# A change to a kernel

A Trainium2 kernel in Tile for eight cores. Each change is traced through the code before it is run; then its result is given, and at the end why.

## The inputs

From the reference program:

~~~python
kernel_name = 'mk_vit_tower_postln_d1_tok_img512_r4_fbab72'
~~~

The reference program's inputs, by name, type and shape, before any split over the cores:

~~~text
x: bfloat16 [64, 84, 84, 3]
L0_tok_conv_w: bfloat16 [16, 16, 15, 128]
L0_tok_conv_b: bfloat16 [128]
L0_tok_gamma: bfloat16 [128]
L0_tok_beta: bfloat16 [128]
L0_tok_dense_w: bfloat16 [128, 128]
L0_tok_dense_b: bfloat16 [128]
L0_attn_K1_w: bfloat16 [128, 128]
L0_attn_K1_b: bfloat16 [128]
L0_attn_Q1_w: bfloat16 [128, 128]
L0_attn_K2_w: bfloat16 [128, 128]
L0_attn_K2_b: bfloat16 [128]
L0_attn_Q2_w: bfloat16 [128, 128]
L0_attn_V_w: bfloat16 [128, 128]
L0_attn_lambda_q1: bfloat16 [8, 1]
L0_attn_lambda_k1: bfloat16 [8, 1]
L0_attn_lambda_q2: bfloat16 [8, 1]
L0_attn_lambda_k2: bfloat16 [8, 1]
L0_attn_gn_w: bfloat16 [128]
L0_attn_gn_b: bfloat16 [128]
L0_attn_out_w: bfloat16 [128, 128]
L0_attn_out_b: bfloat16 [128]
L0_ffn_gfc1_w: bfloat16 [128, 128]
L0_ffn_gfc1_b: bfloat16 [128]
L0_ffn_gfc2_w: bfloat16 [8, 128]
L0_ffn_gfc2_b: bfloat16 [8]
L0_ffn_W1: bfloat16 [512, 128]
L0_ffn_b1: bfloat16 [512]
L0_ffn_W2: bfloat16 [128, 512]
L0_ffn_b2: bfloat16 [128]
L0_ffn_ln_g: bfloat16 [128]
L0_ffn_ln_b: bfloat16 [128]
L0_ffn_tv_W1: bfloat16 [8, 512, 128]
L0_ffn_tv_b1: bfloat16 [8, 512]
L0_ffn_tv_W2: bfloat16 [8, 128, 512]
L0_ffn_tv_b2: bfloat16 [8, 128]
L0_ffn_tv_ln_g: bfloat16 [8, 128]
L0_ffn_tv_ln_b: bfloat16 [8, 128]
~~~

## The kernel

This version passes the check below. Lines that stand in the diff are not repeated here, as marked.

~~~python
# ... lines 1 to 3 stand in the diff
from concourse.replica_groups import logical_to_physical_core_id
from concourse.kernels.custom_comms.operand import get_peer_info
BF = mybir.dt.bfloat16
F32 = mybir.dt.float32
ACT = mybir.ActivationFunctionType
ALU = mybir.AluOpType
AX = mybir.AxisListType
def input_shard_spec():
    c8 = ("core_a", "core_b", "hbm")
    return {"x": (c8, None, None, None), "L0_ffn_tv_W1": (c8, None, None), "L0_ffn_tv_W2": (c8, None, None)}
def _t(h):
    return h[tuple(slice(None) for _ in h.shape)]
def _d(h, offset, dims):
    return bass.AP(_t(h).tensor, offset, [list(d) for d in dims])
def kernel(tc, ins, outs):
    nc = tc.nc
    I = lambda n: ins[n]
    out = outs[0]
    with tc.sbuf_pool(name="sb", bufs=1) as sb, tc.psum_pool(name="ps", bufs=1) as ps:
        ncnt = [0]
        def S(shape, dt, name):
            return sb.tile(shape, dt, name=name)
        def PB(bank, shape, dt, name):
            ncnt[0] += 1
            return ps.tile(shape, dt, name=f"{name}_{ncnt[0]}", offset=2048 * bank)
        nc.scalar.preload_act_table_set("natural_log_exp_and_others")
        xt = S([40, 5 + 18 * 252], BF, "xt")
        nc.vector.memset(xt[0:8, 0:257], 0.0)
        onesq = S([128, 512], BF, "onesq")
        nc.vector.memset(onesq[:], 1.0)
        wc = S([128, 2, 5, 384], BF, "wc")
        nc.sync.dma_start(out=xt[8:40, 2:4541], in_=_d(I("x"), 15 * 252 - 3, [[4032, 4], [21168, 8], [1, 4539]]))
        nc.sync.dma_start(out=xt[0:8, 257:4541], in_=_d(I("x"), 0, [[21168, 8], [1, 4284]]))
        for h in range(2):
            nc.sync.dma_start(
                out=wc[:, h, :, :],
                in_=_d(I("L0_tok_conv_w"), h * 128 * 1920, [[1920, 128], [1, 1920]]),
            )
        xq = S([40, 2, 18, 54], BF, "xq")
        xqc = S([40, 3 * 972 + 64], BF, "xqc")
        nc.vector.memset(xqc[:, 2916:2980], 0.0)
        wrm = PB(7, [128, 512], F32, "wrm")
        for i in range(8):
            nc.tensor.matmul(wrm[:], onesq[:, 0:128], onesq[:], start=True, stop=True)
        ident = S([128, 128], BF, "ident")
        nc.gpsimd.memset(ident[:], 1.0)
        nc.gpsimd.affine_select(out=ident[:], in_=ident[:], compare_op=ALU.is_equal, fill=0.0, base=0,
                                pattern=[[-1, 128]], channel_multiplier=1)
        PBASE = 56
        pm = S([128, 336], BF, "pm")
        nc.vector.memset(pm[:], 0.0)
        nc.vector.tensor_copy(
            pm[:, PBASE:PBASE + 144].rearrange("p (a b) -> p a b", a=8)[:, :, 0:16],
            ident[:].rearrange("p (a b) -> p a b", a=8),
        )
        vec = S([8, 128], BF, "vec")
        for i, n in enumerate(["L0_tok_dense_b", "L0_attn_out_b", "L0_tok_conv_b", "L0_tok_gamma", "L0_tok_beta",
                               "L0_attn_gn_w", "L0_attn_gn_b", "L0_ffn_gfc1_b"]):
            nc.gpsimd.dma_start(out=vec[i:i + 1, :], in_=_d(I(n), 0, [[128, 1], [1, 128]]))
        wn = S([128, 8, 128], BF, "wn")
        wnames = ["L0_attn_Q1_w", "L0_attn_Q2_w", "L0_attn_K1_w", "L0_attn_K2_w", "L0_attn_V_w", "L0_attn_out_w", "L0_ffn_gfc1_w"]
        dw = S([128, 128], BF, "dw")
        nc.sync.dma_start(out=dw[:], in_=_t(I("L0_tok_dense_w")))
        for i, n in enumerate(wnames):
            nc.sync.dma_start(out=wn[:, i, :], in_=_t(I(n)))
        nc.sync.dma_start(out=wn[0:8, 7, :], in_=_t(I("L0_ffn_gfc2_w")))
        w1n = S([128, 2, 4, 128], BF, "w1n")
        w2n = S([128, 2, 512], BF, "w2n")
        nc.sync.dma_start(out=w1n[:, 0, :, :], in_=_d(I("L0_ffn_tv_W1"), 0, [[512, 128], [1, 512]]))
        nc.sync.dma_start(out=w2n[:, 0, :], in_=_d(I("L0_ffn_tv_W2"), 0, [[512, 128], [1, 512]]))
        nc.sync.dma_start(out=w1n[:, 1, :, :], in_=_d(I("L0_ffn_W1"), 0, [[512, 128], [1, 512]]))
        nc.sync.dma_start(out=w2n[:, 1, :], in_=_t(I("L0_ffn_W2")))
        cen = S([128, 128], BF, "cen")
        nc.gpsimd.tensor_scalar_add(cen[:], ident[:], -1.0 / 128.0)
        kbrow = S([1, 8, 2, 16], BF, "kbrow")
        for m, n in enumerate(["L0_attn_K1_b", "L0_attn_K2_b"]):
            nc.gpsimd.dma_start(out=kbrow[:, :, m, :], in_=_d(I(n), 0, [[128, 1], [16, 8], [1, 16]]))
        lamr = S([1, 4, 8], BF, "lamr")
        for i, n in enumerate(["L0_attn_lambda_q1", "L0_attn_lambda_q2", "L0_attn_lambda_k1", "L0_attn_lambda_k2"]):
            nc.gpsimd.dma_start(out=lamr[:, i, :], in_=_d(I(n), 0, [[8, 1], [1, 8]]))
        tvb1 = S([8, 512], BF, "tvb1")
        tvb2 = S([9, 128], BF, "tvb2")
        b1r = S([1, 512], BF, "b1r")
        gb2c = S([8, 1], BF, "gb2c")
        gb2r = S([1, 8], BF, "gb2r")
        lnt = S([9, 2, 128], BF, "lnt")
        nc.gpsimd.dma_start(out=gb2r[:], in_=_d(I("L0_ffn_gfc2_b"), 0, [[8, 1], [1, 8]]))
        nc.gpsimd.dma_start(out=gb2c[:], in_=_d(I("L0_ffn_gfc2_b"), 0, [[1, 8], [1, 1]]))
        nc.sync.dma_start(out=tvb1[:], in_=_t(I("L0_ffn_tv_b1")))
        nc.sync.dma_start(out=b1r[:], in_=_d(I("L0_ffn_b1"), 0, [[512, 1], [1, 512]]))
        nc.sync.dma_start(out=tvb2[0:8, :], in_=_t(I("L0_ffn_tv_b2")))
        nc.sync.dma_start(out=tvb2[8:9, :], in_=_d(I("L0_ffn_b2"), 0, [[128, 1], [1, 128]]))
        for i, (a, b) in enumerate([("L0_ffn_tv_ln_g", "L0_ffn_ln_g"), ("L0_ffn_tv_ln_b", "L0_ffn_ln_b")]):
            nc.sync.dma_start(out=lnt[0:8, i, :], in_=_t(I(a)))
            nc.sync.dma_start(out=lnt[8:9, i, :], in_=_d(I(b), 0, [[128, 1], [1, 128]]))
        mrow = S([1, 2, 8, 2, 8], BF, "mrow")
        nc.gpsimd.memset(mrow[:], 0.0)
        mv_ = mrow[:].rearrange("p m a b c -> p m (a b c)").rearrange("p m (a t d) -> p m a t d", a=4, t=2)
        for m in range(2):
            nc.gpsimd.memset(mv_[:, m, :, m, :], 1.0)
        zt = S([128, 8, 32], BF, "zt")
# ... lines 105 to 111 stand in the diff
        for T in range(2):
            nc.gpsimd.memset(at[T][:], 0.0)
        hones = S([128, 64], BF, "hones")
        nc.gpsimd.memset(hones[:], 0.0)
        for a in range(4):
            nc.gpsimd.memset(hones[32 * a:32 * a + 32, 16 * a:16 * a + 16], 1.0)
        gmat = S([128, 128], F32, "gmat")
        nc.gpsimd.memset(gmat[:], 0.0)
        for g in range(4):
            nc.gpsimd.memset(gmat[32 * g:32 * g + 32, 32 * g:32 * g + 32], 1.0 / 800.0)
# ... lines 122 to 133 stand in the diff
        nc.gpsimd.memset(onef[:], 1.0)
        xb = xt[:].ap[0][0]
        for j in range(2):
            nc.vector.tensor_copy(xq[:, j], bass.AP(xt[:].tensor, 2 + 48 * j, [[xb, 40], [252, 18], [1, 54]]))
            if j == 0:
                nc.vector.memset(xq[:, 0, :, 0:3], 0.0)
        for j in (3, 4, 2):
            d_ = xqc[:, (j - 2) * 972:(j - 1) * 972].rearrange("p (c r x) -> p c r x", c=3, r=18)
            s_ = bass.AP(xt[:].tensor, 2 + 48 * j, [[xb, 40], [1, 3], [252, 18], [3, 18]])
            if j == 2:
                nc.vector.tensor_copy(d_, s_)
            else:
                nc.scalar.activation(d_, s_, ACT.Copy)
        xk = S([126, 3, 3, 200], BF, "xk")
        xkf = xk[:].rearrange("p g c t -> p (g c) t")
        xp = PB(0, [128, 2, 1024], BF, "xp")
        GR = [7, 7, 4]
        def xtr(j, t):
            g, c = divmod(t, 3)
            n = GR[g]
            m = 18 * n
            if j < 2:
                src = bass.AP(xq[:].tensor, j * 972 + g * 378 + c, [[xq[:].ap[0][0], 40], [3, m]])
            else:
                m = 128
                src = xqc[:, (j - 2) * 972 + c * 324 + g * 126:(j - 2) * 972 + c * 324 + g * 126 + 128]
            bk, tt = (0, t) if t < 5 else (1, t - 5)
            nc.tensor.transpose(xp[0:m, bk, tt * 200 + j * 40:tt * 200 + j * 40 + 40], src, ident[0:40, 0:40])
        we = S([128, 3, 384], BF, "we")
        SH = [(0, 0), (0, -1), (0, 1), (-1, 0), (1, 0)]
        fp = [PB(4 + g, [128, 384], F32, "fp") for g in range(3)]
        M = [128, 128, 72]
        folds = [(hf, g, i) for hf, g in [(0, 0), (0, 1), (1, 1), (1, 2)] for i in range(5)]
        def fold(hf, g, i):
            a, b = SH[i]
            off = PBASE + (7 * g - 8 * hf - 1 - a) * 18 - 1 - b
            nc.tensor.matmul(fp[g][0:M[g], :], pm[:, off:off + M[g]],
                             bass.AP(wc[:].tensor, hf * 1920 + i * 384, [[wc[:].ap[0][0], 128], [1, 384]]),
                             start=(i == 0 and (hf == 0 or g == 2)), stop=(i == 4 and (hf == 1 or g == 0)))
        for j in (0, 1, 3, 2, 4):
            for t in range(9):
                xtr(j, t)
        for f in folds:
            fold(*f)
        nc.vector.tensor_copy(xkf[:, 0:5, :], xp[0:126, 0, 0:1000].rearrange("p (t c) -> p t c", t=5))
        nc.scalar.activation(xkf[:, 5:6, :], xp[0:126, 1, 0:200].rearrange("p (t c) -> p t c", t=1), ACT.Copy)
        nc.scalar.activation(we[:, 0, :], fp[0][:], ACT.Copy)
# ... lines 181 to 262 stand in the diff
            K = [126, 126, 72][g]
            nc.tensor.matmul(yp[:], we[0:K, g, c * 128:c * 128 + 128], xk[0:K, g, c, :], start=(t == 0), stop=(t == 8))
        yb = S([128, 8, 25], BF, "yb")
        ypv = yp[:].rearrange("p (j i b) -> p b i j", j=5, i=5)
        ybv = yb[:].rearrange("p b (i j) -> p b i j", i=5)
        nc.vector.tensor_scalar_add(ybv, ypv, cf[:, 2:3])
        yc = PB(4, [128, 200], F32, "yc")
        nc.tensor.matmul(yc[:], cen[:], yb[:].rearrange("p b s -> p (b s)"), start=True, stop=True)
        sq = S([128, 200], BF, "sq")
        nc.scalar.activation(sq[:], yc[:], ACT.Square)
        vp = PB(5, [128, 200], F32, "vp")
        nc.tensor.matmul(vp[:], onesq[:, 0:128], sq[:], start=True, stop=True)
        rs1 = S([128, 200], F32, "rs1")
        nc.scalar.activation(rs1[:], vp[:], ACT.Ln, bias=epst[:, 0:1], scale=1.0 / 128.0)
# ... lines 277 to 295 stand in the diff
                b = T * 4 + i4
                for hg in range(2):
# ... lines 298 to 304 stand in the diff
            mx = S([128, 4, 4, 1], F32, f"mx{T}")
# ... lines 306 to 340 stand in the diff
            rS = S([128, 2, 4, 25], F32, f"rS{T}")
            nc.scalar.activation(rS[:], op[:, 1, :, :, 0:25], ACT.Ln)
# ... lines 343 to 510 stand in the diff
~~~

## The check

Each version is built for the chip and then run in the instruction-level simulator with its race detector on. The run must end, and the outputs must be finite and agree with the reference within bounds. A version can fail by a data race, a semaphore race, a deadlock, NaN or inf, wrong values, a read of memory that it has not written, or a refusal by the build. The simulator fills memory that was never written with NaN and refuses most reads of bytes that still belong to an earlier tile. Tile gives a tile its slot at its first write; tiles of one tag take their slots in the order in which the code first writes them, while other ready work may be reordered; a deadlock over slots is found when the kernel is built.

## Change 1, to the kernel above

~~~diff
--- before.py
+++ after.py
@@ -1,3 +1,4 @@
+import contextlib
 import concourse.bass as bass
 from concourse import mybir
 from concourse.libnrt import PhysicalAddress
@@ -105,7 +106,7 @@
         nc.gpsimd.memset(zt[:], 0.0)
         qt = S([128, 2, 8, 32], BF, "qt")
         nc.gpsimd.memset(qt[:], 0.0)
-        kbd = S([128, 2, 8, 2, 25], BF, "kbd")
+        kbd = S([128, 2, 2, 224], BF, "kbd")
         vbd = S([128, 8, 2, 4, 16], BF, "vbd")
         nc.gpsimd.memset(vbd[:], 0.0)
         at = [S([128, 2, 2, 4, 32], BF, f"at{T}") for T in range(2)]
@@ -122,12 +123,12 @@
         epst = S([128, 2], F32, "epst")
         nc.vector.memset(epst[:, 0:1], 1e-3)
         nc.vector.memset(epst[:, 1:2], 1e-5)
-        gx = S([9, 2, 25, 4], BF, "gx")
+        gx = S([9, 25, 8], BF, "gx")
         nc.gpsimd.memset(gx[:], 1.0)
-        coef = S([9, 100], F32, "coef")
+        coef = S([9, 104], F32, "coef")
         nc.gpsimd.memset(coef[:], 0.03)
         nc.gpsimd.affine_select(out=coef[:], in_=coef[:], compare_op=ALU.is_ge, fill=1.0 - 8 * 0.03, base=7,
-                                pattern=[[0, 100]], channel_multiplier=-1)
+                                pattern=[[0, 104]], channel_multiplier=-1)
         lnf = S([9, 2, 128], F32, "lnf")
         nc.gpsimd.tensor_copy(lnf[:], lnt[:])
         onef = S([1, 128], F32, "onef")
@@ -181,82 +182,15 @@
         nc.scalar.activation(xkf[0:72, 6:9, :], xp[0:72, 1, 200:800].rearrange("p (t c) -> p t c", t=3), ACT.Copy)
         nc.vector.tensor_copy(we[:, 1, :], fp[1][:])
         nc.scalar.activation(we[0:72, 2, :], fp[2][0:72, :], ACT.Copy)
+        def after(*ins):
+            es = contextlib.ExitStack()
+            for i in ins:
+                es.enter_context(tc.issue_after(i.ins))
+            return es
         cp = PB(3, [128, 512], F32, "cp")
-        wp = PB(2, [128, 8, 128], BF, "wp")
-        for i in range(5):
-            nc.tensor.transpose(wp[:, i, :], wn[:, i, :], ident[:])
-        wqk = S([128, 2, 8, 2, 16], BF, "wqk")
-        for u in range(2):
-            nc.vector.tensor_copy(wqk[:, u].rearrange("p h m d -> p m h d"), wp[:, 2 * u:2 * u + 2, :].rearrange("p m (h d) -> p m h d", h=8))
-        dwp = PB(0, [128, 128], BF, "dwp")
-        nc.tensor.transpose(dwp[:], dw[:], ident[:])
-        dwT = S([128, 128], BF, "dwT")
-        nc.scalar.activation(dwT[:], dwp[:], ACT.Copy)
         nc.tensor.matmul(cp[:, 272:280], vec[:], ident[0:8, 0:8], start=True, stop=True)
-        colb = S([128, 8], BF, "colb")
-        nc.scalar.activation(colb[:], cp[:, 272:280], ACT.Copy)
         cf = S([128, 8], F32, "cf")
         nc.vector.tensor_copy(cf[:], cp[:, 272:280])
-        wcp = PB(1, [128, 512], F32, "wcp")
-        nc.tensor.matmul(wcp[:], dwT[:], wqk[:].rearrange("p u h m d -> p (u h m d)"), start=True, stop=True)
-        wcq = S([128, 2, 2, 128], BF, "wcq")
-        nc.scalar.activation(wcq[:].rearrange("p u g d -> p (u g d)"), wcp[:], ACT.Copy, scale=cf[:, 3:4])
-        wd = S([128, 128], BF, "wd")
-        nc.gpsimd.tensor_scalar_mul(wd[:], dw[:], cf[:, 3:4])
-        nc.tensor.matmul(cp[:, 290:291], dw[:], colb[:, 4:5], start=True, stop=True)
-        zb = S([128, 1], F32, "zb")
-        nc.vector.tensor_add(zb[:], cp[:, 290:291], cf[:, 0:1])
-        zbb = S([128, 1], BF, "zbb")
-        nc.vector.tensor_add(zbb[:], cp[:, 290:291], cf[:, 0:1])
-        for g in range(2):
-            w_ = wqk[:].rearrange("p u h m d -> p (u h m d)")
-            nc.tensor.matmul(cp[:, 284 + g:285 + g], w_[:, g * 128:g * 128 + 128], zbb[:], start=True, stop=True)
-            nc.tensor.matmul(cp[:, 286 + g:287 + g], w_[:, 256 + g * 128:384 + g * 128], zbb[:], start=True, stop=False)
-            nc.tensor.matmul(cp[:, 286 + g:287 + g], kbrow[:].rearrange("p h m d -> p (h m d)")[:, g * 128:g * 128 + 128], onesq[0:1, 0:1], start=False, stop=True)
-        for m in range(2):
-            nc.tensor.matmul(cp[:, 288 + m:289 + m], mrow[:, m].rearrange("p a b c -> p (a b c)"), onesq[0:1, 0:1], start=True, stop=True)
-        qkc = S([128, 6], F32, "qkc")
-        nc.vector.tensor_copy(qkc[:], cp[:, 284:290])
-        kbm = S([128, 2], F32, "kbm")
-        nc.vector.tensor_scalar_mul(kbm[:], qkc[:, 4:6], qkc[:, 3:4])
-        def late_prep():
-            for i in range(6, 7):
-                nc.tensor.transpose(wp[:, i, :], wn[:, i, :], ident[:])
-            nc.tensor.transpose(wp[:, 7, 0:8], wn[0:8, 7, :], ident[0:8, 0:8])
-            nc.tensor.transpose(wp[:, 5, :], wn[:, 5, :], ident[:])
-            wrest = S([128, 392], BF, "wrest")
-            nc.scalar.activation(wrest[:], wp[:].rearrange("p i d -> p (i d)")[:, 512:904], ACT.Copy)
-            wo = wrest[:, 128:256]
-            nc.tensor.matmul(cp[:, 0:128], dwT[:], cen[:], start=True, stop=True)
-            nc.tensor.matmul(cp[:, 128:256], wn[:, 5, :], cen[:], start=True, stop=True)
-            wdC = S([128, 128], BF, "wdC")
-            nc.scalar.activation(wdC[:], cp[:, 0:128], ACT.Copy, scale=cf[:, 3:4])
-            wosC = S([128, 128], BF, "wosC")
-            nc.scalar.activation(wosC[:], cp[:, 128:256], ACT.Copy, scale=cf[:, 5:6])
-            nc.tensor.matmul(cp[:, 291:292], wo, colb[:, 6:7], start=True, stop=True)
-            c1 = S([128, 1], F32, "c1")
-            nc.vector.tensor_add(c1[:], cp[:, 291:292], cf[:, 1:2])
-            c2 = S([128, 1], BF, "c2")
-            nc.vector.tensor_add(c2[:], c1[:], zb[:])
-            nc.tensor.matmul(cp[:, 292:293], cen[:], c2[:], start=True, stop=True)
-            for ft in range(4):
-                nc.tensor.matmul(cp[:, 280 + ft:281 + ft], b1r[:].rearrange("p (f t) -> p t f", t=4)[:, ft, :], onesq[0:1, 0:1], start=True, stop=True)
-            lmul = S([1, 2, 8], F32, "lmul")
-            nc.gpsimd.tensor_mul(lmul[:], lamr[:, 0:2, :], lamr[:, 2:4, :])
-            lexp = S([1, 2, 8], F32, "lexp")
-            nc.scalar.activation(lexp[:], lmul[:], ACT.Exp)
-            lneg = S([1, 8, 1], F32, "lneg")
-            nc.gpsimd.tensor_sub(lneg[:, :, 0], lexp[:, 1, :], lexp[:, 0, :])
-            nc.gpsimd.tensor_scalar_add(lneg[:], lneg[:], -0.2)
-            l16 = S([1, 8, 16], F32, "l16")
-            nc.gpsimd.tensor_copy(l16[:], lneg[:].to_broadcast([1, 8, 16]))
-            nc.tensor.matmul(cp[:, 293:294], l16[:].rearrange("p a b -> p (a b)"), onef[:, 0:1], start=True, stop=True)
-            nc.tensor.matmul(cp[:, 294:302], onesq[0:1, 0:128], gb2r[:], start=True, stop=True)
-            lc = S([128, 22], F32, "lc")
-            nc.vector.tensor_copy(lc[:], cp[:, 280:302])
-            gb2f = S([8, 1], F32, "gb2f")
-            nc.gpsimd.tensor_copy(gb2f[:], gb2c[:])
-            return wrest, wdC, wosC, lc, gb2f
         yp = PB(7, [128, 200], F32, "yp")
         for t in range(9):
             g, c = divmod(t, 3)
@@ -277,19 +211,69 @@
         nc.scalar.activation(rs1[:], rs1[:], ACT.Exp, scale=-0.5)
         yn = S([128, 200], BF, "yn")
         nc.vector.tensor_mul(yn[:], yc[:], rs1[:])
+        wp = PB(2, [128, 8, 128], BF, "wp")
+        for i in range(4):
+            nc.tensor.transpose(wp[:, i, :], wn[:, i, :], ident[:])
+        dwp = PB(0, [128, 128], BF, "dwp")
+        nc.tensor.transpose(dwp[:], dw[:], ident[:])
+        wqk = S([128, 2, 8, 2, 16], BF, "wqk")
+        for u in range(2):
+            nc.vector.tensor_copy(wqk[:, u].rearrange("p h m d -> p m h d"), wp[:, 2 * u:2 * u + 2, :].rearrange("p m (h d) -> p m h d", h=8))
+        dwT = S([128, 128], BF, "dwT")
+        nc.scalar.activation(dwT[:], dwp[:], ACT.Copy)
+        colb = S([128, 8], BF, "colb")
+        nc.scalar.activation(colb[:], cp[:, 272:280], ACT.Copy)
+        wcp = PB(1, [128, 512], F32, "wcp")
+        nc.tensor.matmul(wcp[:], dwT[:], wqk[:].rearrange("p u h m d -> p (u h m d)"), start=True, stop=True)
+        wcq = S([128, 2, 2, 128], BF, "wcq")
+        nc.scalar.activation(wcq[:, 0].rearrange("p g d -> p (g d)"), wcp[:, 0:256], ACT.Copy, scale=cf[:, 3:4])
+        nc.vector.tensor_scalar_mul(wcq[:, 1].rearrange("p g d -> p (g d)"), wcp[:, 256:512], cf[:, 3:4])
+        wd = S([128, 128], BF, "wd")
+        nc.gpsimd.tensor_scalar_mul(wd[:], dw[:], cf[:, 3:4])
+        nc.tensor.matmul(cp[:, 290:291], dw[:], colb[:, 4:5], start=True, stop=True)
+        zb = S([128, 1], F32, "zb")
+        nc.vector.tensor_add(zb[:], cp[:, 290:291], cf[:, 0:1])
+        zbb = S([128, 1], BF, "zbb")
+        nc.vector.tensor_copy(zbb[:], zb[:])
+        w_ = wqk[:].rearrange("p u h m d -> p (u h m d)")
+        for g in range(2):
+            nc.tensor.matmul(cp[:, 284 + g:285 + g], w_[:, g * 128:g * 128 + 128], zbb[:], start=True, stop=True)
+            nc.tensor.matmul(cp[:, 286 + g:287 + g], w_[:, 256 + g * 128:384 + g * 128], zbb[:], start=True, stop=False)
+            nc.tensor.matmul(cp[:, 286 + g:287 + g], kbrow[:].rearrange("p h m d -> p (h m d)")[:, g * 128:g * 128 + 128], onesq[0:1, 0:1], start=False, stop=True)
+        for m in range(2):
+            nc.tensor.matmul(cp[:, 288 + m:289 + m], mrow[:, m].rearrange("p a b c -> p (a b c)"), onesq[0:1, 0:1], start=True, stop=True)
+        qkc = S([128, 6], F32, "qkc")
+        nc.vector.tensor_copy(qkc[:], cp[:, 284:290])
+        kbm = S([128, 2], F32, "kbm")
+        nc.vector.tensor_scalar_mul(kbm[:], qkc[:, 4:6], qkc[:, 3:4])
+        wown = S([128, 8, 128], BF, "wown")
+        wbase = S([128, 8, 128], BF, "wbase")
+        wall = S([128, 8, 8, 128], BF, "wall")
+        def fw_transpose(u, w, bank):
+            tw = PB(bank, [128, 4, 128], BF, "tw")
+            for ft in range(4):
+                src = w1n[:, u, ft, :] if w == 0 else w2n[:, u, :].rearrange("p (f t) -> p t f", t=4)[:, ft, :]
+                nc.tensor.transpose(tw[:, ft, :], src, ident[:])
+            return tw
+        for h in range(2):
+            nc.vector.tensor_copy(wown[:, 4 * h:4 * h + 4], fw_transpose(0, h, h)[:])
+        with tc.collective(replica_groups=[list(range(8))], shared_outs=[wall[:]], sems=1) as cc:
+            (recv,) = cc.sems
+            inc = cc.remote_dma_broadcast_einops(wall[:].rearrange("p e w d -> p e (w d)"), wown[:].rearrange("p w d -> p (w d)"),
+                                                 remote_sem=recv, repeat="R p f -> S p R f")
+            cc.wait_inc(recv, inc, acquire=[wall[:]])
         qp = PB(6, [128, 2, 200], F32, "qp")
         kp = PB(7, [128, 2, 200], F32, "kp")
         for g in range(2):
             nc.tensor.matmul(qp[:, g, :], wcq[:, 0, g, :], yn[:], start=True, stop=True)
-            nc.tensor.matmul(kp[:, g, :], wcq[:, 1, g, :], yn[:], start=True, stop=True)
+            pe_k = nc.tensor.matmul(kp[:, g, :], wcq[:, 1, g, :], yn[:], start=True, stop=True)
         for g in range(2):
-            nc.scalar.activation(qt[:, g, :, 0:25], qp[:, g, :].rearrange("p (b s) -> p b s", b=8), ACT.Identity, bias=qkc[:, g:g + 1])
+            ac_q = nc.scalar.activation(qt[:, g, :, 0:25], qp[:, g, :].rearrange("p (b s) -> p b s", b=8), ACT.Identity, bias=qkc[:, g:g + 1])
             for m in range(2):
-                src = kp[:, g, :].rearrange("p (b s) -> p b s", b=8)
                 if g == 1 and m == 1:
-                    nc.scalar.activation(kbd[:, g, :, m, :], src, ACT.Identity, bias=kbm[:, m:m + 1], scale=qkc[:, 4 + m:5 + m])
+                    ac_q = nc.scalar.activation(kbd[:, g, m, 0:200], kp[:, g, :], ACT.Identity, bias=kbm[:, m:m + 1], scale=qkc[:, 4 + m:5 + m])
                 else:
-                    nc.vector.tensor_scalar(kbd[:, g, :, m, :], src, qkc[:, 2 + g:3 + g], qkc[:, 4 + m:5 + m], op0=ALU.add, op1=ALU.mult)
+                    dv_k = nc.vector.tensor_scalar(kbd[:, g, m, 0:200], kp[:, g, :], qkc[:, 2 + g:3 + g], qkc[:, 4 + m:5 + m], op0=ALU.add, op1=ALU.mult)
         sp = PB(4, [128, 4, 512], F32, "sp")
         for T in range(2):
             for i4 in range(4):
@@ -298,7 +282,7 @@
                     for a in range(4):
                         o_ = sp[32 * i4:32 * i4 + 32, a, T * 100 + hg * 50:T * 100 + hg * 50 + 50]
                         nc.tensor.matmul(o_, qt[32 * a:32 * a + 32, hg, b, :],
-                                         kbd[32 * a:32 * a + 32, hg, b].rearrange("p m k -> p (m k)"),
+                                         kbd[32 * a:32 * a + 32, hg, :, b * 25:b * 25 + 25],
                                          start=True, stop=True, tile_position=(32 * a, 32 * i4))
         def smax(T):
             sv = sp[:, :, T * 100:T * 100 + 100].rearrange("p a (g k) -> p a g k", k=25)
@@ -306,35 +290,74 @@
             nc.vector.tensor_reduce(out=mx[:, :, :, 0], in_=sv, op=ALU.max, axis=AX.X)
             e0 = S([128, 4, 4, 25], F32, f"e0{T}")
             nc.vector.tensor_sub(e0[:], sv, mx[:].to_broadcast([128, 4, 4, 25]))
-            nc.scalar.activation(at[T][:, :, :, :, 0:25].rearrange("p g m a k -> p a (g m) k"), e0[:], ACT.Exp, scale=0.25)
+            return nc.scalar.activation(at[T][:, :, :, :, 0:25].rearrange("p g m a k -> p a (g m) k"), e0[:], ACT.Exp, scale=0.25)
         smax(0)
-        zp = PB(3, [128, 200], F32, "zp")
-        nc.tensor.matmul(zp[:], wd[:], yn[:], start=True, stop=True)
-        nc.scalar.activation(zt[:, :, 0:25], zp[:].rearrange("p (b s) -> p b s", b=8), ACT.Identity, bias=zb[:, 0:1])
-        wrest, wdC, wosC, lc, gb2f = late_prep()
-        wv, wg1, wg2 = wrest[:, 0:128], wrest[:, 256:384], wrest[:, 384:392]
-        vps = PB(2, [128, 8, 2, 16], F32, "vps")
-        for b in range(8):
+        ac_e1 = smax(1)
+        with after(pe_k, ac_q, dv_k):
+            zp = PB(3, [128, 200], F32, "zp")
+            nc.tensor.matmul(zp[:], wd[:], yn[:], start=True, stop=True)
+            nc.scalar.activation(zt[:, :, 0:25], zp[:].rearrange("p (b s) -> p b s", b=8), ACT.Identity, bias=zb[:, 0:1])
+            for i in range(4, 7):
+                nc.tensor.transpose(wp[:, i, :], wn[:, i, :], ident[:])
+            nc.tensor.transpose(wp[:, 7, 0:8], wn[0:8, 7, :], ident[0:8, 0:8])
+            wrest = S([128, 392], BF, "wrest")
+            nc.scalar.activation(wrest[:], wp[:].rearrange("p i d -> p (i d)")[:, 512:904], ACT.Copy)
+            wv, wo, wg1, wg2 = wrest[:, 0:128], wrest[:, 128:256], wrest[:, 256:384], wrest[:, 384:392]
+            vps = PB(2, [128, 8, 2, 16], F32, "vps")
+            for b in range(8):
+                for a in range(4):
+                    nc.tensor.matmul(vps[32 * a:32 * a + 32, b], zt[:, b, :],
+                                     wv.rearrange("p (g a d) -> p a g d", g=2, a=4)[:, a], start=True, stop=True)
             for a in range(4):
-                nc.tensor.matmul(vps[32 * a:32 * a + 32, b], zt[:, b, :],
-                                 wv.rearrange("p (g a d) -> p a g d", g=2, a=4)[:, a], start=True, stop=True)
-        for a in range(4):
-            e = slice(32 * a, 32 * a + 32)
-            nc.scalar.activation(vbd[e, :, :, a, :], vps[e], ACT.Copy)
-        smax(1)
-        on = S([128, 2, 25, 4], BF, "on")
+                e = slice(32 * a, 32 * a + 32)
+                nc.scalar.activation(vbd[e, :, :, a, :], vps[e], ACT.Copy)
+            nc.scalar.activation(wbase[:, 0:4], fw_transpose(1, 0, 1)[:], ACT.Copy)
+            c3 = PB(3, [128, 512], F32, "c3")
+            nc.tensor.matmul(c3[:, 0:128], dwT[:], cen[:], start=True, stop=True)
+            nc.tensor.matmul(c3[:, 128:256], wn[:, 5, :], cen[:], start=True, stop=True)
+            wdC = S([128, 128], BF, "wdC")
+            nc.scalar.activation(wdC[:], c3[:, 0:128], ACT.Copy, scale=cf[:, 3:4])
+            wosC = S([128, 128], BF, "wosC")
+            nc.scalar.activation(wosC[:], c3[:, 128:256], ACT.Copy, scale=cf[:, 5:6])
+            nc.tensor.matmul(c3[:, 256:257], wo, colb[:, 6:7], start=True, stop=True)
+            c1 = S([128, 1], F32, "c1")
+            nc.vector.tensor_add(c1[:], c3[:, 256:257], cf[:, 1:2])
+            c2 = S([128, 1], BF, "c2")
+            nc.gpsimd.tensor_add(c2[:], c1[:], zb[:])
+            for ft in range(4):
+                nc.tensor.matmul(c3[:, 260 + ft:261 + ft], b1r[:].rearrange("p (f t) -> p t f", t=4)[:, ft, :], onesq[0:1, 0:1], start=True, stop=True)
+            lmul = S([1, 2, 8], F32, "lmul")
+            nc.gpsimd.tensor_mul(lmul[:], lamr[:, 0:2, :], lamr[:, 2:4, :])
+            lexp = S([1, 2, 8], F32, "lexp")
+            nc.scalar.activation(lexp[:], lmul[:], ACT.Exp)
+            lneg = S([1, 8, 1], F32, "lneg")
+            nc.gpsimd.tensor_sub(lneg[:, :, 0], lexp[:, 1, :], lexp[:, 0, :])
+            nc.gpsimd.tensor_scalar_add(lneg[:], lneg[:], -0.2)
+            l16 = S([1, 8, 16], F32, "l16")
+            nc.gpsimd.tensor_copy(l16[:], lneg[:].to_broadcast([1, 8, 16]))
+            nc.tensor.matmul(c3[:, 265:266], l16[:].rearrange("p a b -> p (a b)"), onef[:, 0:1], start=True, stop=True)
+            nc.tensor.matmul(c3[:, 264:265], cen[:], c2[:], start=True, stop=True)
+            nc.tensor.matmul(c3[:, 266:274], onesq[0:1, 0:128], gb2r[:], start=True, stop=True)
+            lc = S([128, 14], F32, "lc")
+            nc.vector.tensor_copy(lc[:], c3[:, 260:274])
+            gb2f = S([8, 1], F32, "gb2f")
+            nc.gpsimd.tensor_copy(gb2f[:], gb2c[:])
+        o = S([128, 8, 25], F32, "o")
+        st = S([128, 2, 8], F32, "st")
         def attn(T):
+            i_ = slice(4 * T, 4 * T + 4)
             tp = PB(T, [128, 4, 128], BF, f"tp{T}")
             for q in range(4):
                 nc.tensor.transpose(tp[:, q, :], at[T][:].rearrange("p g m a k -> p (g m) (a k)")[:, q, :], ident[:])
             att = S([128, 2, 2, 128], BF, f"att{T}")
-            nc.vector.tensor_copy(att[:, 0].rearrange("p m q -> p (m q)"), tp[:, 0:2, :].rearrange("p m q -> p (m q)"))
-            nc.scalar.activation(att[:, 1].rearrange("p m q -> p (m q)"), tp[:, 2:4, :].rearrange("p m q -> p (m q)"), ACT.Copy)
+            nc.vector.tensor_copy(att[:].rearrange("p g m q -> p (g m q)"), tp[:].rearrange("p m q -> p (m q)"))
             atv = att[:].rearrange("p g m (i q) -> p g m i q", i=4)
             op = PB(2 + T, [128, 2, 2, 4, 32], F32, f"op{T}")
             for hg in range(2):
                 h = slice(64 * hg, 64 * hg + 64)
                 nc.tensor.matmul(op[h, 1, :, :, 0:25], hones[:], atv[:, hg, :, :, 0:25], start=True, stop=True)
+            for hg in range(2):
+                h = slice(64 * hg, 64 * hg + 64)
                 for i4 in range(4):
                     nc.tensor.matmul(op[h, 0, :, i4, 0:25], vbd[:, T * 4 + i4, hg].rearrange("p a d -> p (a d)"),
                                      atv[:, hg, :, i4, 0:25], start=True, stop=True)
@@ -343,168 +366,157 @@
             nc.scalar.activation(rS[:], rS[:], ACT.Exp, scale=-1.0)
             ow = S([128, 2, 4, 25], F32, f"ow{T}")
             nc.vector.tensor_mul(ow[:], op[:, 0, :, :, 0:25], rS[:])
-            o = S([128, 4, 25], F32, f"o{T}")
-            nc.vector.scalar_tensor_tensor(o[:], ow[:, 1], lc[:, 13:14], ow[:, 0], op0=ALU.mult, op1=ALU.add)
+            nc.vector.scalar_tensor_tensor(o[:, i_], ow[:, 1], lc[:, 5:6], ow[:, 0], op0=ALU.mult, op1=ALU.add)
             osq = S([128, 4, 25], F32, f"osq{T}")
-            nc.scalar.activation(osq[:], o[:], ACT.Square)
-            st = S([128, 2, 4], F32, f"st{T}")
-            nc.vector.tensor_reduce(out=st[:, 0, :], in_=o[:], op=ALU.add, axis=AX.X)
-            nc.vector.tensor_reduce(out=st[:, 1, :], in_=osq[:], op=ALU.add, axis=AX.X)
-            gp = PB(4 + T, [128, 8, 1], F32, f"gp{T}")
-            nc.tensor.matmul(gp[:, :, 0], gmat[:], st[:].rearrange("p a b -> p (a b)"), start=True, stop=True)
-            gv = S([128, 4], F32, f"gv{T}")
-            nc.scalar.activation(gv[:], gp[:, 0:4, 0], ACT.Square)
-            nc.vector.tensor_sub(gv[:], gp[:, 4:8, 0], gv[:])
-            grs = S([128, 4, 1], F32, f"grs{T}")
-            nc.scalar.activation(grs[:, :, 0], gv[:], ACT.Ln, bias=epst[:, 1:2])
-            nc.scalar.activation(grs[:], grs[:], ACT.Exp, scale=-0.5)
-            oc = S([128, 4, 25], F32, f"oc{T}")
-            nc.vector.tensor_sub(oc[:], o[:], gp[:, 0:4, :].to_broadcast([128, 4, 25]))
-            nc.vector.tensor_mul(on[:, T].rearrange("p s i -> p i s"), oc[:], grs[:].to_broadcast([128, 4, 25]))
-        hx = S([128, 2, 25, 4], BF, "hx")
-        def ln2(T):
-            rp = PB(6 + T, [128, 100], F32, f"rp{T}")
-            nc.tensor.matmul(rp[:], wdC[:], yn[:].rearrange("p (t i s) -> p t s i", t=2, i=4)[:, T], start=True, stop=False)
-            nc.tensor.matmul(rp[:], wosC[:], on[:, T].rearrange("p s i -> p (s i)"), start=False, stop=True)
-            s2 = S([128, 100], BF, f"s2{T}")
-            nc.scalar.activation(s2[:], rp[:], ACT.Square, bias=lc[:, 12:13])
-            v2 = PB(4 + T, [128, 100], F32, f"v2{T}")
-            nc.tensor.matmul(v2[:], onesq[:, 0:128], s2[:], start=True, stop=True)
-            r2 = S([128, 100], F32, f"r2{T}")
-            nc.scalar.activation(r2[:], v2[:], ACT.Ln, bias=epst[:, 1:2], scale=1.0 / 128.0)
-            nc.scalar.activation(r2[:], r2[:], ACT.Exp, scale=-0.5)
-            nc.vector.scalar_tensor_tensor(hx[:, T].rearrange("p s i -> p (s i)"), rp[:], lc[:, 12:13], r2[:], op0=ALU.add, op1=ALU.mult)
-        G = [S([128, 8, 4], BF, f"G{T}") for T in range(2)]
-        xg = [S([128, 8, 25, 4], BF, f"xg{T}") for T in range(2)]
-        def gscale(dst, src, T, e0=0, e1=8):
+            nc.scalar.activation(osq[:], o[:, i_], ACT.Square)
+            nc.vector.tensor_reduce(out=st[:, 0, i_], in_=o[:, i_], op=ALU.add, axis=AX.X)
+            nc.vector.tensor_reduce(out=st[:, 1, i_], in_=osq[:], op=ALU.add, axis=AX.X)
+        attn(0)
+        attn(1)
+        gp = PB(4, [128, 16, 1], F32, "gp")
+        pe_gp = nc.tensor.matmul(gp[:, :, 0], gmat[:], st[:].rearrange("p a b -> p (a b)"), start=True, stop=True)
+        gv = S([128, 8], F32, "gv")
+        nc.scalar.activation(gv[:], gp[:, 0:8, 0], ACT.Square)
+        nc.vector.tensor_sub(gv[:], gp[:, 8:16, 0], gv[:])
+        grs = S([128, 8, 1], F32, "grs")
+        nc.scalar.activation(grs[:, :, 0], gv[:], ACT.Ln, bias=epst[:, 1:2])
+        nc.scalar.activation(grs[:], grs[:], ACT.Exp, scale=-0.5)
+        oc = S([128, 8, 25], F32, "oc")
+        nc.vector.tensor_sub(oc[:], o[:], gp[:, 0:8, :].to_broadcast([128, 8, 25]))
+        on = S([128, 25, 8], BF, "on")
+        nc.vector.tensor_mul(on[:].rearrange("p s b -> p b s"), oc[:], grs[:].to_broadcast([128, 8, 25]))
+        hx = S([128, 25, 8], BF, "hx")
+        hxf = hx[:].rearrange("p s b -> p (s b)")
+        rp = PB(6, [128, 200], F32, "rp")
+        nc.tensor.matmul(rp[:], wdC[:], yn[:].rearrange("p (b s) -> p s b", b=8), start=True, stop=False)
+        pe_rp = nc.tensor.matmul(rp[:], wosC[:], on[:].rearrange("p s b -> p (s b)"), start=False, stop=True)
+        s2 = S([128, 200], BF, "s2")
+        nc.scalar.activation(s2[:], rp[:], ACT.Square, bias=lc[:, 4:5])
+        v2 = PB(5, [128, 200], F32, "v2")
+        pe_v2 = nc.tensor.matmul(v2[:], onesq[:, 0:128], s2[:], start=True, stop=True)
+        r2 = S([128, 200], F32, "r2")
+        nc.scalar.activation(r2[:], v2[:], ACT.Ln, bias=epst[:, 1:2], scale=1.0 / 128.0)
+        nc.scalar.activation(r2[:], r2[:], ACT.Exp, scale=-0.5)
+        nc.vector.scalar_tensor_tensor(hxf, rp[:], lc[:, 4:5], r2[:], op0=ALU.add, op1=ALU.mult)
+        G = S([128, 8, 8], BF, "G")
+        xg = S([128, 8, 25, 8], BF, "xg")
+        def gscale(dst, src, e0=0, e1=8):
             n = e1 - e0
-            s_ = bass.AP(src.tensor, src.offset, [[src.ap[0][0], 128], [0, n], [4, 25], [1, 4]])
-            g_ = bass.AP(G[T][:].tensor, 4 * e0, [[G[T][:].ap[0][0], 128], [4, n], [0, 25], [1, 4]])
+            s_ = bass.AP(src.tensor, src.offset, [[src.ap[0][0], 128], [0, n], [8, 25], [1, 8]])
+            g_ = bass.AP(G[:].tensor, 8 * e0, [[G[:].ap[0][0], 128], [8, n], [0, 25], [1, 8]])
             nc.vector.tensor_mul(dst[:, e0:e1], s_, g_)
-        def gates(T):
-            hT = hx[:, T].rearrange("p s i -> p (s i)")
-            gh = PB(6 + T, [128, 100], F32, f"gh{T}")
-            nc.tensor.matmul(gh[:], wg1, hT, start=True, stop=True)
-            ghr = S([128, 25, 4], F32, f"ghr{T}")
-            nc.scalar.activation(ghr[:].rearrange("p s i -> p (s i)"), gh[:], ACT.Relu, bias=cf[:, 7:8])
-            ghs = S([128, 4], F32, f"ghs{T}")
-            nc.vector.tensor_reduce(out=ghs[:], in_=ghr[:].rearrange("p s i -> p i s"), op=ALU.add, axis=AX.X)
-            pr = S([128, 8, 4], BF, f"pr{T}")
-            wg2b = bass.AP(wrest[:].tensor, 384, [[wrest[:].ap[0][0], 128], [1, 8], [0, 4]])
-            ghsb = bass.AP(ghs[:].tensor, 0, [[ghs[:].ap[0][0], 128], [0, 8], [1, 4]])
-            nc.vector.tensor_mul(pr[:], wg2b, ghsb)
-            ghb = S([128, 4], BF, f"ghb{T}")
-            nc.gpsimd.tensor_copy(ghb[:], ghs[:])
-            gq = PB(4 + T, [128, 64], F32, f"gq{T}")
-            nc.tensor.matmul(gq[:, 0:32], onesq[:, 0:128], pr[:].rearrange("p e b -> p (e b)"), start=True, stop=True)
-            nc.tensor.matmul(gq[0:8, 32:36], wg2, ghb[:], start=True, stop=True)
-            gb = bass.AP(lc[:].tensor, 14, [[lc[:].ap[0][0], 128], [1, 8], [0, 4]])
-            nc.vector.scalar_tensor_tensor(G[T][:], gq[:, 0:32].rearrange("p (e b) -> p e b", e=8), 1.0 / 25.0, gb, op0=ALU.mult, op1=ALU.add)
-            gscale(xg[T], hx[:, T], T, 0, 4)
-            gscale(xg[T], hx[:, T], T, 4, 8)
-            gqb = bass.AP(gq[:].tensor, gq[:].offset + 32, [[gq[:].ap[0][0], 8], [0, 25], [1, 4]])
-            nc.scalar.activation(gx[0:8, T], gqb, ACT.Identity, bias=gb2f[:, 0:1], scale=1.0 / 25.0)
-        lp = None
-        lng = S([100, 128], F32, "lng")
-        mine = S([100, 2, 128], BF, "mine")
-        hr = [S([128, 4, 100], BF, f"hr{T}") for T in range(2)]
-        hg_ = [[S([128, 8, 25, 4], BF, f"hg{T}{ft}") for ft in range(4)] for T in range(2)]
-        fo, hq = [None, None], [None, None]
-        def rstd(varap, eps_i, name):
+        gh = PB(7, [128, 200], F32, "gh")
+        pe_gh = nc.tensor.matmul(gh[:], wg1, hxf, start=True, stop=True)
+        ghr = S([128, 25, 8], F32, "ghr")
+        ac_gh = nc.scalar.activation(ghr[:].rearrange("p s b -> p (s b)"), gh[:], ACT.Relu, bias=cf[:, 7:8])
+        ghs = S([128, 8], F32, "ghs")
+        nc.vector.tensor_reduce(out=ghs[:], in_=ghr[:].rearrange("p s b -> p b s"), op=ALU.add, axis=AX.X)
+        pr = S([128, 8, 8], BF, "pr")
+        wg2b = bass.AP(wrest[:].tensor, 384, [[wrest[:].ap[0][0], 128], [1, 8], [0, 8]])
+        ghsb = bass.AP(ghs[:].tensor, 0, [[ghs[:].ap[0][0], 128], [0, 8], [1, 8]])
+        nc.vector.tensor_mul(pr[:], wg2b, ghsb)
+        ghb = S([128, 8], BF, "ghb")
+        nc.gpsimd.tensor_copy(ghb[:], ghs[:])
+        gq = PB(4, [128, 128], F32, "gq")
+        pe_gq = nc.tensor.matmul(gq[:, 0:64], onesq[:, 0:128], pr[:].rearrange("p e b -> p (e b)"), start=True, stop=True)
+        nc.tensor.matmul(gq[0:8, 64:72], wg2, ghb[:], start=True, stop=True)
+        gb = bass.AP(lc[:].tensor, 6, [[lc[:].ap[0][0], 128], [1, 8], [0, 8]])
+        nc.vector.scalar_tensor_tensor(G[:], gq[:, 0:64].rearrange("p (e b) -> p e b", e=8), 1.0 / 25.0, gb, op0=ALU.mult, op1=ALU.add)
+        for e0, e1 in [(0, 2), (2, 4), (4, 8)]:
+            gscale(xg[:], hx[:], e0, e1)
+        gqb = bass.AP(gq[:].tensor, gq[:].offset + 64, [[gq[:].ap[0][0], 8], [0, 25], [1, 8]])
+        nc.scalar.activation(gx[0:8], gqb, ACT.Identity, bias=gb2f[:, 0:1], scale=1.0 / 25.0)
+        with after(pe_gp, ac_gh):
+            nc.scalar.activation(wbase[:, 4:8], fw_transpose(1, 1, 1)[:], ACT.Copy)
+        gxf = gx[:].rearrange("p s b -> p (s b)")
+        H = [(0, 104), (104, 200)]
+        lng = S([104, 128], F32, "lng")
+        mine = [S([104, 128], BF, "mine0"), S([96, 128], BF, "mine1")]
+        hr = S([128, 4, 200], BF, "hr")
+        hg_ = [S([128, 8, 25, 8], BF, f"hg{ft}") for ft in range(4)]
+        FB = [0, 5, 4, 1]
+        def f1(ft):
+            fps = PB(FB[ft], [128, 200], F32, f"f1{ft}")
+            nc.tensor.matmul(fps[:], wbase[:, ft, :], hxf, start=True, stop=False)
+            for e in range(8):
+                nc.tensor.matmul(fps[:], wall[:, e, ft, :], xg[:, e].rearrange("p s b -> p (s b)"), start=False, stop=False)
+            nc.tensor.matmul(fps[:], tvb1[:].rearrange("p (f t) -> p t f", t=4)[:, ft, :], gxf[0:8], start=False, stop=True)
+            nc.scalar.activation(hr[:, ft, :], fps[:], ACT.Relu, bias=lc[:, ft:ft + 1])
+            src = hr[:, ft, :]
+            gscale(hg_[ft][:], src)
+        fo = [PB(2 + u, [H[u][1] - H[u][0], 128], F32, f"fo{u}") for u in range(2)]
+        hq = [None, None]
+        def f2(u, ft):
+            h = slice(*H[u])
+            if ft == 0:
+                nc.tensor.matmul(fo[u][:], hxf[:, h], ident[:], start=True, stop=False)
+                nc.tensor.matmul(fo[u][:], gxf[:, h], tvb2[:], start=False, stop=False)
+            nc.tensor.matmul(fo[u][:], hr[:, ft, h], wbase[:, 4 + ft, :], start=False, stop=False)
+            for e in range(8):
+                nc.tensor.matmul(fo[u][:], hg_[ft][:, e].rearrange("p s b -> p (s b)")[:, h], wall[:, e, 4 + ft, :],
+                                 start=False, stop=(ft == 3 and e == 7))
+        for ft in range(4):
+            f1(ft)
+        for ft in range(2):
+            for u in range(2):
+                f2(u, ft)
+        for u in range(2):
+            f2(u, 2)
+            f2(u, 3)
+        with after(pe_gq):
+            lp = PB(7, [104, 128], F32, "lp")
+            nc.tensor.matmul(lp[:], coef[:], lnf[:, 0, :], start=True, stop=True)
+            nc.scalar.activation(lng[:], lp[:], ACT.Copy)
+            hqp = PB(6, [104, 2, 128], F32, "hqp")
+            for u in range(2):
+                n = H[u][1] - H[u][0]
+                hq[u] = hqp[0:n, u, :]
+                nc.tensor.matmul(hq[u], coef[:, 0:n], lnf[:, 1, :], start=True, stop=False)
+                nc.tensor.matmul(hq[u], hxf[:, slice(*H[u])], ident[:], start=False, stop=True)
+        def rstd(varap, name):
             r = S([varap.shape[0], 1], F32, name)
-            nc.scalar.activation(r[:], varap, ACT.Ln, bias=epst[0:varap.shape[0], eps_i:eps_i + 1])
+            nc.scalar.activation(r[:], varap, ACT.Ln, bias=epst[0:varap.shape[0], 1:2])
             nc.scalar.activation(r[:], r[:], ACT.Exp, scale=-0.5)
             return r
-        def stats(src, name):
-            s6 = S([100, 6], F32, name + "s")
+        def stats(src, n, name):
+            s6 = S([n, 6], F32, name + "s")
             nc.vector.bn_stats(s6[:], src)
-            mv = S([100, 2], F32, name + "m")
+            mv = S([n, 2], F32, name + "m")
             nc.vector.bn_aggr(mv[:], s6[:])
             return mv
-        def f1(T, ft):
-            fps = PB(ft % 2, [128, 100], F32, f"f1{T}{ft}")
-            nc.tensor.matmul(fps[:], wbase[:, ft, :], hx[:, T].rearrange("p s i -> p (s i)"), start=True, stop=False)
-            for e in range(8):
-                nc.tensor.matmul(fps[:], wall[:, e, ft, :], xg[T][:, e].rearrange("p s i -> p (s i)"), start=False, stop=False)
-            nc.tensor.matmul(fps[:], tvb1[:].rearrange("p (f t) -> p t f", t=4)[:, ft, :], gx[0:8, T].rearrange("p s i -> p (s i)"), start=False, stop=True)
-            nc.scalar.activation(hr[T][:, ft, :], fps[:], ACT.Relu, bias=lc[:, ft:ft + 1])
-            gscale(hg_[T][ft], hr[T][:, ft, :], T)
-        def f2(T, ft):
-            if ft == 0:
-                fo[T] = PB(2 + T, [100, 128], F32, f"fo{T}")
-                nc.tensor.matmul(fo[T][:], hx[:, T].rearrange("p s i -> p (s i)"), ident[:], start=True, stop=False)
-                nc.tensor.matmul(fo[T][:], gx[:, T].rearrange("p s i -> p (s i)"), tvb2[:], start=False, stop=False)
-            nc.tensor.matmul(fo[T][:], hr[T][:, ft, :], wbase[:, 4 + ft, :], start=False, stop=False)
-            for e in range(8):
-                nc.tensor.matmul(fo[T][:], hg_[T][ft][:, e].rearrange("p s i -> p (s i)"), wall[:, e, 4 + ft, :],
-                                 start=False, stop=(ft == 3 and e == 7))
-        def resid(T):
-            hq[T] = PB(6 + T, [100, 128], F32, f"hq{T}")
-            nc.tensor.matmul(hq[T][:], coef[:], lnf[:, 1, :], start=True, stop=False)
-            nc.tensor.matmul(hq[T][:], hx[:, T].rearrange("p s i -> p (s i)"), ident[:], start=False, stop=True)
-        def ln34(T):
-            mv = stats(fo[T][:], f"l3{T}")
-            r = rstd(mv[:, 1:2], 1, f"r3{T}")
-            t1 = S([100, 128], F32, f"t1{T}")
-            nc.vector.scalar_tensor_tensor(t1[:], fo[T][:], mv[:, 0:1], lng[:], op0=ALU.subtract, op1=ALU.mult)
-            t2 = S([100, 128], F32, f"t2{T}")
-            nc.vector.scalar_tensor_tensor(t2[:], t1[:], r[:, 0:1], hq[T][:], op0=ALU.mult, op1=ALU.add)
-            mv = stats(t2[:], f"l4{T}")
-            r = rstd(mv[:, 1:2], 1, f"r4{T}")
-            nc.vector.tensor_scalar(mine[:, T, :], t2[:], mv[:, 0:1], r[:, 0:1], op0=ALU.subtract, op1=ALU.mult)
-        wown = S([128, 8, 128], BF, "wown")
-        wbase = S([128, 8, 128], BF, "wbase")
-        wall = S([128, 8, 8, 128], BF, "wall")
-        for u, dst in enumerate([wown, wbase]):
-            tpw = PB(u, [128, 8, 128], BF, "tw")
-            for ft in range(4):
-                nc.tensor.transpose(tpw[:, ft, :], w1n[:, u, ft, :], ident[:])
-                nc.tensor.transpose(tpw[:, 4 + ft, :], w2n[:, u, :].rearrange("p (f t) -> p t f", t=4)[:, ft, :], ident[:])
-            if u == 0:
-                nc.vector.tensor_copy(dst[:], tpw[:])
-            else:
-                nc.scalar.activation(dst[:, 0:4], tpw[:, 0:4], ACT.Copy)
-                nc.scalar.activation(dst[:, 4:8], tpw[:, 4:8], ACT.Copy)
-        with tc.collective(replica_groups=[list(range(8))], shared_outs=[wall[:]], sems=1) as cc:
-            (recv,) = cc.sems
-            inc = cc.remote_dma_broadcast_einops(wall[:].rearrange("p e w d -> p e (w d)"), wown[:].rearrange("p w d -> p (w d)"),
-                                                 remote_sem=recv, repeat="R p f -> S p R f")
-            cc.wait_inc(recv, inc, acquire=[wall[:]])
-        attn(0)
-        attn(1)
-        ln2(0)
-        gates(0)
-        ln2(1)
-        gates(1)
-        f1(0, 0); f1(0, 1); f2(0, 0); f1(0, 2); f2(0, 1); f1(0, 3); f2(0, 2)
-        f1(1, 0); f2(0, 3); f1(1, 1); f2(1, 0); f1(1, 2); f2(1, 1); f1(1, 3); f2(1, 2); f2(1, 3)
-        lp = PB(6, [100, 128], F32, "lp")
-        nc.tensor.matmul(lp[:], coef[:], lnf[:, 0, :], start=True, stop=True)
-        nc.scalar.activation(lng[:], lp[:], ACT.Copy)
-        for T in range(2):
-            resid(T)
-        ln34(0)
-        ln34(1)
+        def ln34(u):
+            n = H[u][1] - H[u][0]
+            mv = stats(fo[u][:], n, f"l3{u}")
+            r = rstd(mv[:, 1:2], f"r3{u}")
+            t1 = S([n, 128], F32, f"t1{u}")
+            nc.vector.scalar_tensor_tensor(t1[:], fo[u][:], mv[:, 0:1], lng[0:n], op0=ALU.subtract, op1=ALU.mult)
+            t2 = S([n, 128], F32, f"t2{u}")
+            nc.vector.scalar_tensor_tensor(t2[:], t1[:], r[:, 0:1], hq[u], op0=ALU.mult, op1=ALU.add)
+            mv = stats(t2[:], n, f"l4{u}")
+            r = rstd(mv[:, 1:2], f"r4{u}")
+            nc.vector.tensor_scalar(mine[u][:], t2[:], mv[:, 0:1], r[:, 0:1], op0=ALU.subtract, op1=ALU.mult)
+        for u in range(2):
+            ln34(u)
         land = tc.dram_tile([1600, 128], BF, name="land")
         ld = land[:]
         zz = S([128, 1600], BF, "zz")
         nc.gpsimd.memset(zz[:], 0.0)
         nc.sync.dma_start(out=bass.AP(ld.tensor, ld.offset, [[1600, 128], [1, 1600]]), in_=zz[:])
+        SP_ = [(0, 13), (13, 12)]
+        half = [bass.AP(ld.tensor, ld.offset + s0 * 128, [[3200, 64], [1, n * 128]]) for s0, n in SP_]
         with tc.collective(replica_groups=[list(range(8))], shared_outs=[ld], sems=2) as cc:
             for arm in tc.SwitchCoreId([mybir.EngineType.Pool], n=256):
                 rank = arm.logical % 8
                 base = arm.logical - rank
                 addr = [PhysicalAddress.from_phys(logical_to_physical_core_id(base + r, arm.node_id_4), arm.node_id_4) for r in range(8)]
                 to = get_peer_info(arm.pa, addr[0])
-                for T in range(2):
-                    dst = bass.AP(ld.tensor, ld.offset + rank * 25600 + T * 12800, [[128, 25], [3200, 4], [1, 128]])
-                    cc.remote_dma(dst, mine[:, T, :], remote_sem=cc.sems[T], pid=to.peer_pid,
+                for u, (s0, n) in enumerate(SP_):
+                    dst = bass.AP(ld.tensor, ld.offset + rank * 25600 + s0 * 128, [[128, n], [3200, 8], [1, 128]])
+                    cc.remote_dma(dst, mine[u][:], remote_sem=cc.sems[u], pid=to.peer_pid,
                                   routing_id=to.peer_routing_id, dma_engine_mask=to.peer_dma_mask)
                 if rank == 0:
                     inc = sum(get_peer_info(p, addr[0]).peer_dma_mask.bit_count() for p in addr)
-                    for T in range(2):
-                        cc.wait_inc(cc.sems[T], inc, acquire=[bass.AP(ld.tensor, ld.offset + T * 12800, [[25600, 8], [1, 12800]])])
-        for T in range(2):
-            (nc.sync if T == 0 else nc.scalar).dma_start(
-                out=_d(out, T * 12800, [[25600, 8], [1600, 8], [1, 1600]]),
-                in_=bass.AP(ld.tensor, ld.offset + T * 12800, [[25600, 8], [1600, 8], [1, 1600]]))
+                    for u in range(2):
+                        cc.wait_inc(cc.sems[u], inc, acquire=[half[u]])
+        for u, (s0, n) in enumerate(SP_):
+            (nc.sync if u == 0 else nc.scalar).dma_start(out=_d(out, s0 * 128, [[3200, 64], [1, n * 128]]), in_=half[u])
~~~

### Trace

1. The hunks in order.
   - `contextlib` is imported.
   - `kbd` becomes [128,2,2,224].
   - `gx` becomes [9,25,8], and `coef` becomes 104 wide.
   - Weight preparation moves from before the convolution to after `yn`; `late_prep` is dissolved into a block under `after(pe_k, ac_q, dv_k)`. Banks 0 to 3 carry `dwp`, `tw`, `wcp`, `wp`, `vps`, `cp`, `zp`, `c3`.
   - The weight broadcast into `wall` moves ahead of q/k.
   - Both `smax` calls come before the value path.
   - `attn` writes halves of shared `o` and `st`; group norm, LN2, gates and FFN are merged to 200 columns, in banks 4 to 7 and 0 to 5.
   - The final split becomes 13 and 12 tokens: `mine`, `half`, `cc.sems[u]`.

2. `kbd` has no memset. Is an unwritten byte read? The writes cover `kbd[:, g, m, 0:200]` for all four (g,m). The reads are `kbd[..., hg, :, b * 25:b * 25 + 25]`: b=0 gives 0:25, b=4 gives 100:125, b=7 gives 175:200. Columns 200:224 are never read. The operand is (m,k) = 2x25 and the output is 50 columns, the order `sv` expects.

3. `cp` after the move. Column 272:280 feeds `cf` and `colb`; 290 feeds `zb`; 284:290 feeds `qkc`. All six columns are written: 284,285; 286,287; 288,289. The 286 pair is start then accumulate, with no other start written between them in bank 3, so the clearing of `has_written` by a bank-mate does not bite. The wait for `cp`'s readers goes with `zp = PB(3, ...)`.

4. `wp`: transposes 0 to 3 now precede `wqk`, and 4 to 7 come in the later block. `wrest` reads elements 512:904, which is i=4,5,6 and eight columns of 7. All are written, by `range(4, 7)` and `wp[:, 7, 0:8]`. The offsets 0, 128, 256, 384 name V, out, gfc1, gfc2, as `wnames` lists them.

5. `lc` is renumbered. `c3[:, 260:274]`: 260-263 are b1, 264 is `cen` times `c2`, 265 is lambda, 266-273 are gb2. So lc 0-3, 4, 5, 6-13. The uses are `lc[:, ft:ft + 1]`, `lc[:, 4:5]`, `lc[:, 5:6]` and offset 6 in `gb`. They agree, and every column is written.

6. New engine placements. `nc.gpsimd.tensor_add(c2...)` reads `c1` and `zb`, both SBUF, so the Trainium skill's rule that GpSimd cannot touch PSUM holds. `wcq[:, 1]` on Vector and `wcq[:, 0]` on Scalar read one bank, `wcp`. Two engines on one bank and quadrant collide on the chip by the PSUM page, reads included; Tile orders a same-bank pair on different engines within a tensor.

7. Batch merge. `o[:, i_]` with T=0 fills 0:4 and T=1 fills 4:8; `st` [128,2,8] becomes 16 columns, `gp[:, 0:8]` means and `8:16` squares. `on` is (s,b); `yn` is viewed `p s b`; `hx` and `xg` use b of 8 with steps `[8, 25], [1, 8]`, and `G` is read with `[0, 25], [1, 8]`. Last trip of `gscale`: e0=4, e1=8, G offset 32, reaching 63. It fits.

8. `gq` [128,128]: columns 0:64 and, on partitions 0:8, 64:72. The second start clears bits only, and neither group accumulates later. `gqb` begins at offset 64 over 8 partitions. `gx` partition 8 keeps 1.0 for `tvb2` row 8.

9. `hqp` holds two accumulation groups in bank 6. Could u=1's start fall between u=0's pair? All four matmuls write one tile, `hqp`, in one bank, where Tile gives two TensorE instructions queue order, so the written order stands: start, accumulate, start, accumulate. The first group is finished before the second clears bits.

10. Slot cycle. `f1(2)` uses bank 4, as do `gp` and `gq`. Its first matmul needs only `wbase` and `hxf`; its later ones need `xg`, hence `G`, hence `gq`. If it took bank 4 before `gq`, the build would find a cycle. `gq` is written earlier in the code. The removed code had the same exposure, more strongly: `hq[1]` in bank 7 opened with `coef` and `lnf` alone, ready long before `gh1`, on which its second matmul depends, and that version built. Tiles at a fixed bank therefore appear to be taken in code order; this is an inference, not a stated rule.

11. Other bank chains. Bank 0: `xp`, `dwp`, `tw`, `tp0`, `f10`. Bank 1: `xp`, `wcp`, `tw`, `tw`, `tp1`, `tw`, `f13`. Bank 2: `wp`, `vps`, `op0`, `fo0`. Bank 3: `cp`, `zp`, `c3`, `op1`, `fo1`. Bank 5: `fp`, `vp`, `sp`, `v2`, `f11`. Bank 6: `fp`, `qp`, `sp`, `rp`, `hqp`. Bank 7: `wrm`, `yp`, `kp`, `sp`, `gh`, `lp`. Each predecessor's last reader feeds forward only. `issue_after` edges all point at earlier instructions, so they add no cycle.

12. Broadcast. `wown` is filled whole by h=0 and h=1 before the send; `wall` is read only in `f1`/`f2`, after `wait_inc(... acquire=[wall[:]])`. No earlier tile accesses `wall`.

13. Output. `mine0` has 104 rows = 13 tokens x 8, `mine1` 96 = 12 x 8. The destination starts at rank*25600 + s0*128 with dims [n,8,128]. Rank 7, u=1, last token 24, b=7: 179200+3072+22400+128 = 204800, the exact end. `half[0]` covers 1664 of each 3200 and `half[1]` the other 1536, disjoint. Each has its own semaphore with the same `inc`, and each out DMA reads just its acquired half.

14. Sizes: `hg_` four of 3200 B replaces eight of 1600 B; `xg` likewise. `bn_stats` runs on n=104 and 96, with `lng[0:n]` and `coef[:, 0:n]` matching.

15. Nothing certain is found. The riskiest new access is `f1(2)` opening bank 4, closed by `gq` being written first in the code and by the removed `hq` tiles, which built with the same shape of dependence. A slot deadlock is the remaining doubt; the forecast is a pass.

Verdict before the run: it passes the check (chance of passing: 71 in 100).

### Result

The version passed the check.

## Why change 1 passed

A near version deadlocked:

~~~text
concourse.bass_interp.DeadlockException: Deadlock detected!
Tile tp1_23_593 (needed by I-594, InstMatmult from kernel.py::354) is waiting for a slot of tag 'offset=2048 bytes=2048 bufs=1 align_bytes=32' of pool 'ps' (bufs=1); all of that tag's slots are held by tw_19_521.
If the tiles on a line above must be live at the same time, raise bufs= for their tag or give some of them another tag.
If tiles on the same bytes must be live at the same time, give one of them other bytes, for example with offset= or a larger ring window.
Core 0, ins I-595, InstMatmult from kernel.py::354 deadlocked waiting for instruction I-594, InstMatmult from kernel.py::354 to start in instruction I-595
[cut]
~~~

From that version to this one (the hunks that bear on the fault; one other is left out):

~~~diff
--- before.py
+++ after.py
@@ -250,14 +250,12 @@
         wbase = S([128, 8, 128], BF, "wbase")
         wall = S([128, 8, 8, 128], BF, "wall")
-        tws = [None, None]
-        def fw_transpose(u):
-            tws[u] = PB(u, [128, 8, 128], BF, "tw")
+        def fw_transpose(u, w, bank):
+            tw = PB(bank, [128, 4, 128], BF, "tw")
             for ft in range(4):
-                nc.tensor.transpose(tws[u][:, ft, :], w1n[:, u, ft, :], ident[:])
-            for ft in range(4):
-                nc.tensor.transpose(tws[u][:, 4 + ft, :], w2n[:, u, :].rearrange("p (f t) -> p t f", t=4)[:, ft, :], ident[:])
-        fw_transpose(0)
+                src = w1n[:, u, ft, :] if w == 0 else w2n[:, u, :].rearrange("p (f t) -> p t f", t=4)[:, ft, :]
+                nc.tensor.transpose(tw[:, ft, :], src, ident[:])
+            return tw
         for h in range(2):
-            nc.vector.tensor_copy(wown[:, 4 * h:4 * h + 4], tws[0][:, 4 * h:4 * h + 4])
+            nc.vector.tensor_copy(wown[:, 4 * h:4 * h + 4], fw_transpose(0, h, h)[:])
         with tc.collective(replica_groups=[list(range(8))], shared_outs=[wall[:]], sems=1) as cc:
             (recv,) = cc.sems
@@ -314,6 +312,5 @@
                 e = slice(32 * a, 32 * a + 32)
                 nc.scalar.activation(vbd[e, :, :, a, :], vps[e], ACT.Copy)
-            fw_transpose(1)
-            nc.scalar.activation(wbase[:, 0:4], tws[1][:, 0:4], ACT.Copy)
+            nc.scalar.activation(wbase[:, 0:4], fw_transpose(1, 0, 1)[:], ACT.Copy)
             c3 = PB(3, [128, 512], F32, "c3")
             nc.tensor.matmul(c3[:, 0:128], dwT[:], cen[:], start=True, stop=True)
@@ -430,6 +427,6 @@
         gqb = bass.AP(gq[:].tensor, gq[:].offset + 64, [[gq[:].ap[0][0], 8], [0, 25], [1, 8]])
         nc.scalar.activation(gx[0:8], gqb, ACT.Identity, bias=gb2f[:, 0:1], scale=1.0 / 25.0)
-        with after(ac_gh):
-            nc.scalar.activation(wbase[:, 4:8], tws[1][:, 4:8], ACT.Copy)
+        with after(pe_gp, ac_gh):
+            nc.scalar.activation(wbase[:, 4:8], fw_transpose(1, 1, 1)[:], ACT.Copy)
         gxf = gx[:].rearrange("p s b -> p (s b)")
         H = [(0, 104), (104, 200)]
~~~

The weakest place was bank 1, where `tw` and `tp1` share one slot (bufs=1).

In the near version `tws[1]` held all eight transposes. Its first half was copied early, but its second half only by `nc.scalar.activation(wbase[:, 4:8], tws[1][:, 4:8], ACT.Copy)` inside `with after(ac_gh)`. `ac_gh` reads `gh`, which needs `hx`, `on`, `st` and so `attn(1)`, which opens with `tp1` in bank 1. The tile could not be freed until an instruction ran that needed its slot. The message names that pair: `tp1_23_593` waits on the slot "held by tw_19_521".

This version splits the tile. `fw_transpose(1, 0, 1)` is written and wholly read by the copy to `wbase[:, 0:4]`, which needs nothing from `attn`, so it frees bank 1 before `tp1`. `fw_transpose(1, 1, 1)` is another tile, written after `tp1` in code order and held behind `pe_gp`, so its late copy blocks nothing that `ac_gh` needs. `f1(3)` takes bank 1 last and, for its slot, waits only for that copy.

The check states the deciding rule: a slot is taken at the first write, in code order within a tag. The message shows the rest: with bufs=1 a later tile of the tag waits while an earlier one still holds the slot.

On a chip. No chip run of this version is shown, and a pass in the simulator leaves that open.

The trace in hindsight. Step 11 came nearest: its bank 1 chain is right, but "Each predecessor's last reader feeds forward only" is stated without tracing the `wbase` copies, the real risk. Step 11: "all point at earlier instructions, so they add no cycle" is a false inference; in the near version `after(ac_gh)` also pointed at an earlier instruction, and it closed a cycle through the slot, because `ac_gh` needed `tp1`, which needed bank 1.

Step 4: "as `wnames` lists them" is false for gfc2; `wnames` has seven names, and `L0_ffn_gfc2_w` is loaded by its own DMA.

Step 10: "gh1, on which its second matmul depends" is false; that matmul reads `hx[:, T]`, made from `rp1`, and `gh1` only reads it. Step 10: "an inference, not a stated rule" is too weak; the check states the order of first writes for tiles of one tag, and only that a fixed bank makes a tag, for tiles of the same bytes and bufs, was left to infer until the message showed it. Step 15 builds on that `hq` comparison.

The pass settles the doubt about a slot cycle in bank 4.

To carry over. When a change shares one PSUM slot among tiles and delays a tile's last reader with `issue_after`, trace what that reader depends on and check that none of it needs a later tile of the same slot.
